# A change to a kernel

A Trainium2 kernel in Tile for eight cores. Each change is traced through the code before it is run; then its result is given, and at the end why.

## The inputs

From the reference program:

~~~python
kernel_name = 'mk_adaln_d1_jaxref_r4_593f93'
~~~

The reference program's inputs, by name, type and shape, before any split over the cores:

~~~text
L0_attn_hidden_states: bfloat16 [4, 512, 512]
L0_attn_q_w: bfloat16 [512, 512]
L0_attn_q_b: bfloat16 [512]
L0_attn_k_w: bfloat16 [512, 512]
L0_attn_k_b: bfloat16 [512]
L0_attn_v_w: bfloat16 [512, 512]
L0_attn_v_b: bfloat16 [512]
L0_attn_o_w: bfloat16 [512, 512]
L0_attn_o_b: bfloat16 [512]
L0_ffn_W1: bfloat16 [2048, 512]
L0_ffn_W2: bfloat16 [512, 2048]
L0_ffn_W3: bfloat16 [2048, 512]
L0_c: bfloat16 [4, 512]
L0_wmod: bfloat16 [512, 3072]
~~~

## The kernel

This version passes the check below.

~~~python
import ml_dtypes
import numpy as np
import concourse.bass as bass
import concourse.tile as tile
from concourse import mybir
from concourse.libnrt import PhysicalAddress, get_dma_mask_from_physical, logical_to_physical_core_id
BF = mybir.dt.bfloat16
F32 = mybir.dt.float32
ACTF = mybir.ActivationFunctionType
OP = mybir.AluOpType
P = 128
ET = mybir.EngineType
ALL = ("core_a", "core_b", "hbm")
def input_shard_spec():
    return {
        "L0_attn_hidden_states": (("core_a", "core_b"), "hbm", None),
        "L0_attn_q_w": (ALL, None),
        "L0_attn_k_w": (ALL, None),
        "L0_attn_v_w": (ALL, None),
        "L0_attn_o_w": (ALL, None),
        "L0_ffn_W1": (ALL, None),
        "L0_ffn_W2": (ALL, None),
        "L0_ffn_W3": (ALL, None),
        "L0_wmod": (None, ALL),
    }
def _hadamard(n):
    h = np.ones((1, 1))
    while h.shape[0] < n:
        h = np.block([[h, h], [h, -h]])
    return h
def _consts():
    c = np.zeros((P, 3 * P), np.float32)
    c[:, 0:P] = np.eye(P)
    c[:, P : 2 * P] = np.kron(np.eye(8), _hadamard(16))
    c[:, 2 * P : 3 * P] = _hadamard(P)
    return c.astype(ml_dtypes.bfloat16)
def kernel(tc: tile.TileContext, ins: dict, outs: list) -> None:
    nc = tc.nc
    with tc.manual_schedule(engines={ET.PE, ET.Activation, ET.DVE, ET.Pool, ET.SP}):
        _body(tc, nc, ins, outs)
def _rank_phys(arm, rank):
    return logical_to_physical_core_id(arm.logical - arm.logical % 8 + rank, arm.node_id_4)
def _route(src, dst, node):
    pa = PhysicalAddress.from_phys(dst, node_id=node)
    return {"pid": pa.pnc, "routing_id": pa.rid, "dma_engine_mask": get_dma_mask_from_physical(src, dst)}
def _body(tc, nc, ins, outs):
    out = outs[0]
    x_in = ins["L0_attn_hidden_states"][:, :, :].flatten_outer_dims()
    cst_d = nc.inline_tensor(_consts(), name="cst")
    groups = [list(range(8))]
    V, S, PE = nc.vector, nc.scalar, nc.tensor
    def after(inst, dep):
        tc.add_manual_dep(
            inst.ins,
            dep.ins.name,
            mybir.DependencyInfo(mybir.DependencyClass.Sync, mybir.DependencyReason.DATA),
            reason="late load",
        )
    with tc.sbuf_pool(name="sb", bufs=1) as sb, tc.psum_pool(name="ps", bufs=1) as ps:
        def T(shape, dt, name):
            return sb.tile(shape, dt, name=name)
        def tp(shape):
            return ps.tile(shape, BF, name="mm", tag="mm", bufs=5)
        def mm(shape):
            return ps.tile(shape, F32, name="mm", tag="mm", bufs=5)
        def res(shape):
            return ps.tile(shape, F32, name="res", tag="res", bufs=3)
        identt = T([P, P], BF, "identt")
        cst = T([P, 2 * P], BF, "cst")
        wk = T([64, 512], BF, "wk")
        wv = T([64, 512], BF, "wv")
        wq = T([64, 512], BF, "wq")
        wo = T([64, 512], BF, "wo")
        w1 = T([P, 2, 512], BF, "w1")
        w3 = T([P, 2, 512], BF, "w3")
        w2 = T([P, 8, P], BF, "w2")
        wm = T([P, 4, 384], BF, "wm")
        xt = T([P, 2, 512], BF, "xt")
        ct = T([4, 512], BF, "ct")
        qb4 = T([4, P], BF, "qb4")
        kbz = T([P, 512], BF, "kbz")
        obz = T([P, 512], BF, "obz")
        vbz = T([P, 512], BF, "vbz")
        tiny = T([1, 2], F32, "tiny")
        bd_r = T([P, 4, 4, 33], BF, "bd_r")
        warm = T([P, 512], BF, "warm")
        V.memset(tiny[:], 0.0)
        V.memset(bd_r[:], 0.0)
        V.memset(warm[:], 0.0)
        V.memset(kbz[:], 0.0)
        V.memset(vbz[:], 0.0)
        V.memset(obz[:], 0.0)
        nc.sync.dma_start(out=identt[:], in_=cst_d[:, 0:P])
        S.dma_start(out=ct[:], in_=ins["L0_c"][:, :])
        nc.gpsimd.dma_start(out=wk[:], in_=ins["L0_attn_k_w"][:, :])
        nc.gpsimd.dma_start(out=wm[:], in_=ins["L0_wmod"][:, :].rearrange("(k p) c -> p k c", p=P))
        nc.sync.dma_start(out=xt[:, 0, :], in_=x_in[0:P, :])
        nc.sync.dma_start(out=xt[:, 1, :], in_=x_in[P : 2 * P, :])
        nc.sync.dma_start(out=wv[:], in_=ins["L0_attn_v_w"][:, :])
        nc.sync.dma_start(out=kbz[0:1, :], in_=ins["L0_attn_k_b"][:].rearrange("(k p) -> k p", k=1))
        nc.sync.dma_start(out=qb4[:], in_=ins["L0_attn_q_b"][:].rearrange("(k p) -> k p", p=P))
        nc.sync.dma_start(out=wq[:], in_=ins["L0_attn_q_w"][:, :])
        nc.sync.dma_start(out=wo[:], in_=ins["L0_attn_o_w"][:, :])
        nc.sync.dma_start(out=vbz[0:1, :], in_=ins["L0_attn_v_b"][:].rearrange("(k p) -> k p", k=1))
        nc.sync.dma_start(out=obz[0:1, :], in_=ins["L0_attn_o_b"][:].rearrange("(k p) -> k p", k=1))
        ident = identt[:]
        bdh = cst[:, 0:P]
        h128 = cst[:, P : 2 * P]
        sel = T([P, P], BF, "sel")
        V.memset(sel[:], 0.0)
        V.memset(sel[0:1, :], 1.0)
        nhalf = T([P, 2], F32, "nhalf")
        V.memset(nhalf[:], -0.5)
        vaug = T([P, 2, 16, 33], BF, "vaug")
        V.memset(vaug[:, :, :, 32:33], 1.0)
        bd_l = T([P, 4, 4, 33], BF, "bd_l")
        V.memset(bd_l[:], 0.0)
        S.activation(tiny[:, 1:2], tiny[:, 0:1], ACTF.Silu)
        batch = V.snap(V.partition_id() // 2)
        wkT_l = T([P, 4, 64], BF, "wkT_l")
        wvT_l = T([P, 4, 64], BF, "wvT_l")
        wqT_l = T([P, 4, 64], BF, "wqT_l")
        woT_l = T([P, 4, 64], BF, "woT_l")
        w13T_l = [[T([P, 4, P], BF, f"w13T_l{a}{w}") for w in range(2)] for a in range(2)]
        w2T_l = T([P, 16, 64], BF, "w2T_l")
        mod_l = T([P, 3, 4], F32, "mod_l")
        ych = [(0, 0, 256), (0, 256, 512), (1, 0, 256), (1, 256, 512)]
        y_l = [T([P, hi - lo], BF, f"y_l{c}") for c, (t, lo, hi) in enumerate(ych)]
        wkT = T([P, 8, 4, 64], BF, "wkT")
        wvT = T([P, 8, 4, 64], BF, "wvT")
        wqT = T([P, 4, 8, 64], BF, "wqT")
        woT = T([P, 8, 4, 64], BF, "woT")
        w13T = [[T([P, 8, 4, P], BF, f"w13T{a}{w}") for w in range(2)] for a in range(2)]
        w2T = T([P, 8, 16, 64], BF, "w2T")
        mod_g = T([P, 8, 3, 4], F32, "mod_g")
        y_g = [T([P, 8, hi - lo], BF, f"y_g{c}") for c, (t, lo, hi) in enumerate(ych)]
        with tc.collective(
            replica_groups=groups,
            shared_outs=[t[:] for t in (wkT, wvT, wqT, woT, *w13T[0], *w13T[1], w2T, mod_g, bd_r, *y_g)],
            sems=15,
        ) as cc:
            sems = iter(cc.sems)
            def gather(dst, src, pat):
                s = next(sems)
                inc = cc.remote_dma_broadcast_einops(dst[:], src, remote_sem=s, repeat=pat)
                cc.wait_inc(s, inc, acquire=[dst[:]])
            def copy(eng, dst, src):
                return (V.tensor_copy if eng == 0 else S.copy)(dst, src)
            def prep4(nat, rows, dst, eng):
                pt = tp([P, 4, rows])
                for i in range(4):
                    PE.transpose(pt[:, i, :], nat[:, i * P : (i + 1) * P], ident[0:rows, 0:rows])
                src = pt[:] if len(dst.shape) == 3 else pt[:].rearrange("p a (w c) -> p w a c", w=2)
                return copy(eng, dst, src)
            def prep_tr(nat):
                pt = tp([P, 4, P])
                for i in range(4):
                    PE.transpose(pt[:, i, :], nat[:, i * P : (i + 1) * P], ident)
                return pt
            def fill(n):
                pf = mm([P, 512])
                for _ in range(n):
                    PE.matmul(pf[:], warm[:, 0:P], warm[:], start=True, stop=True)
            fill(4)
            ksem = next(sems)
            def k_gather(p0):
                return cc.remote_dma_broadcast_einops(wkT[p0 : p0 + 64], wkT_l[p0 : p0 + 64], remote_sem=ksem, repeat="R p a b -> S p R a b")
            st1 = T([P, 2, 6], F32, "st1")
            mv1 = T([P, 2, 2], F32, "mv1")
            rs1 = T([P, 2], F32, "rs1")
            n1 = T([P, 2, 512], BF, "n1")
            def ln_stat(src, t, st, mv, rs):
                V.bn_stats(st[:, t, :], src)
                V.bn_aggr(mv[:, t, :], st[:, t, :])
                V.tensor_scalar(rs[:, t : t + 1], mv[:, t, 1:2], 1e-5, None, OP.add)
                nc.gpsimd.tensor_tensor(rs[:, t : t + 1], rs[:, t : t + 1], nhalf[:, t : t + 1], OP.pow)
            def ln_apply(src, dst, t, mv, rs):
                return V.tensor_scalar(dst[:, t, :], src, mv[:, t, 0:1], rs[:, t : t + 1], OP.subtract, OP.mult)
            sc = T([4, 512], BF, "sc")
            S.activation(sc[:], ct[:], ACTF.Silu)
            S.activation(tiny[:, 1:2], tiny[:, 0:1], ACTF.Exp)
            scT = T([P, 4, 4], BF, "scT")
            pt = tp([P, 4, 4])
            for k in range(4):
                PE.transpose(pt[:, k, :], sc[:, k * P : (k + 1) * P], ident[0:4, 0:4])
            copy(0, scT[:], pt[:])
            prep4(wk, 64, wkT_l[:], 0)
            kinc = k_gather(0)
            fill(2)
            ln_stat(xt[:, 0, :], 0, st1, mv1, rs1)
            pm = mm([P, 3, 4])
            for j in range(3):
                for k in range(4):
                    PE.matmul(pm[:, j, :], wm[:, k, j * P : (j + 1) * P], scT[:, k, :], start=(k == 0), stop=(k == 3))
            copy(1, mod_l[:], pm[:])
            gather(mod_g, mod_l[:], "R p a b -> S p R a b")
            kinc += k_gather(64)
            cc.wait_inc(ksem, kinc, acquire=[wkT[:]])
            prep4(wv, 64, wvT_l[:], 1)
            prep4(wq, 64, wqT_l[:], 1)
            pks = [res([P, 512]) for _ in range(2)]
            for t in range(2):
                PE.matmul(pks[t][:], sel[:], kbz[:], start=True, stop=False)
            ln_stat(xt[:, 1, :], 1, st1, mv1, rs1)
            gather(wvT, wvT_l[:], "R p a b -> S p R a b")
            ln_apply(xt[:, 0, :], n1, 0, mv1, rs1)
            ln_apply(xt[:, 1, :], n1, 1, mv1, rs1)
            gather(wqT, wqT_l[:], "R p a c -> S p a R c")
            mod = T([P, 24], F32, "mod")
            mg = mod_g[:].rearrange("p r j b -> p (r j) b")
            V.tensor_copy(mod[:], mg[:, :, bass.ds(batch, 1)].rearrange("p a b -> p (a b)"))
            modv = mod[:].rearrange("p (c i) -> p c i", c=6)
            sc1 = T([P, 2, 4], F32, "sc1")
            V.tensor_scalar(sc1[:], modv[:, 1:5:3, :], 1.0, None, OP.add)
            def hT_tr(n_, t, nv):
                pts = [tp([P, nv, P]), tp([P, 4 - nv, P])]
                for i in range(4):
                    b_ = i >= nv
                    PE.transpose(pts[b_][:, i - b_ * nv, :], n_[:, t, i * P : (i + 1) * P], ident)
                return [pts[i >= nv][:, i - (i >= nv) * nv, :] for i in range(4)]
            def hT_ev(src, t, nv):
                last = None
                for i in range(4):
                    s, b = sc1[:, 0, i : i + 1], modv[:, 0, i : i + 1]
                    o = hT[:, i, t * P : (t + 1) * P]
                    if i >= nv:
                        last = S.activation(o, src[i], ACTF.Identity, bias=b, scale=s)
                    else:
                        V.tensor_scalar(o, src[i], s, b, OP.mult, OP.add)
                return last
            hT = T([P, 4, 256], BF, "hT")
            h0 = hT_tr(n1, 0, 2)
            fill(1)
            h1 = hT_tr(n1, 1, 3)
            hT_ev(h0, 0, 2)
            hT_ev(h1, 1, 3)
            fill(1)
            prep4(wo, 64, woT_l[:], 0)
            gather(woT, woT_l[:], "R p a c -> S p R a c")
            pt = tp([P, 4])
            PE.transpose(pt[:], qb4[:], ident[0:4, 0:4])
            gsel = T([P, 2, 4], F32, "gsel")
            gabs = T([P, 2, 4], F32, "gabs")
            gcol = T([P, 2, 4], BF, "gcol")
            gm = modv[:, 2:6:3, :]
            V.tensor_scalar(gsel[:], gm, 0.0, 0.5, OP.is_ge, OP.subtract)
            V.scalar_tensor_tensor(gabs[:], gm, -1.0, gm, OP.mult, OP.max)
            V.tensor_scalar(gabs[:], gabs[:], 0.25, 2.0, OP.max, OP.mult)
            V.tensor_tensor(gcol[:], gsel[:], gabs[:], OP.mult)
            qbc = T([P, 3, 4], F32, "qbc")
            V.tensor_scalar(qbc[:, 0, :], pt[:], -1.0, None, OP.mult)
            V.tensor_scalar(qbc[:, 1, :], pt[:], 1.0, None, OP.add)
            V.tensor_copy(qbc[:, 2, :], pt[:])
            gbc = [T([P, 512], BF if n == 0 else F32, f"gbc{n}") for n in range(3)]
            def gate_mm(n, alloc=mm):
                pg = alloc([P, 512])
                for i in range(4):
                    PE.matmul(pg[:, i * P : (i + 1) * P], gcol[:, n, i : i + 1].to_broadcast([P, P]), ident, start=True, stop=True)
                return pg
            kp = T([P, 2, 512], BF, "kp")
            ke = T([P, 2, 512], BF, "ke")
            pv = [mm([P, 512])]
            pqs = {}
            qpT = T([P, 4, 256], BF, "qpT")
            qe = T([P, 4, 256], BF, "qe")
            gob = T([P, 512], BF, "gob")
            wos = T([P, 4, 8, 64], BF, "wos")
            v16 = "p (h e) -> p h e"
            def k_mm(t):
                for i in range(4):
                    PE.matmul(pks[t][:], hT[:, i, t * P : (t + 1) * P], wkT[:, :, i, :], start=False, stop=(i == 3))
            def k_relu(t):
                return S.activation(ke[:, t, :], pks[t][:], ACTF.Relu, scale=-1.0)
            def k_exp(t):
                S.activation(ke[:, t, :], ke[:, t, :], ACTF.Exp, scale=-1.0)
            def k_max(t):
                V.scalar_tensor_tensor(kp[:, t, :], pks[t][:], 1.0, ke[:, t, :], OP.add, OP.max)
            def q_mm(m):
                pq = pqs[m] = mm([P, 256])
                for i in range(4):
                    PE.matmul(pq[:], wqT[:, i, 2 * m : 2 * m + 2, :].rearrange("p r c -> p (r c)"), hT[:, i, :], start=(i == 0), stop=(i == 3))
            def q_relu(m):
                S.activation(qe[:, m, :], pqs[m][:], ACTF.Relu, bias=qbc[:, 0, m : m + 1], scale=-1.0)
            def q_exp(m):
                S.activation(qe[:, m, :], qe[:, m, :], ACTF.Exp, scale=-1.0)
            def q_max(m):
                V.scalar_tensor_tensor(qpT[:, m, :], pqs[m][:], qbc[:, 1, m : m + 1], qe[:, m, :], OP.add, OP.max)
            def wos_scale(i):
                nc.gpsimd.tensor_tensor(wos[:, i], woT[:, :, i, :], gbc[0][:].rearrange("p (r c) -> p r c", c=64), OP.mult)
            def w13_gather(a, w):
                gather(w13T[a][w], w13T_l[a][w][:], "R p a b -> S p R a b")
            k_mm(0)
            late = k_relu(0)
            k_exp(0)
            for dst, src in (
                (w1[:], ins["L0_ffn_W1"][:, :].rearrange("(a p) i -> p a i", p=P)),
                (w3[:], ins["L0_ffn_W3"][:, :].rearrange("(a p) i -> p a i", p=P)),
                (cst[:], cst_d[:, P : 3 * P]),
                (w2[:], ins["L0_ffn_W2"][:, :].flatten().rearrange("(g p f) -> p g f", p=P, f=P)),
            ):
                after(nc.sync.dma_start(out=dst, in_=src), late)
            k_mm(1)
            k_relu(1)
            k_exp(1)
            PE.matmul(pv[0][:], sel[:], vbz[:], start=True, stop=False)
            pg = gate_mm(0, res)
            for i in range(4):
                PE.matmul(pv[0][:], hT[:, i, 0:P], wvT[:, :, i, :], start=False, stop=(i == 3))
            S.copy(vaug[:, 0, :, 0:32], pv[0][:].rearrange(v16, e=32))
            k_max(0)
            V.tensor_copy(gbc[0][:], pg[:])
            k_max(1)
            q_mm(0)
            q_relu(0)
            q_exp(0)
            wos_scale(0)
            for h in range(2):
                hs = slice(256 * h, 256 * h + 256)
                pvh = mm([P, 256])
                PE.matmul(pvh[:], sel[:], vbz[:, hs], start=True, stop=False)
                for i in range(4):
                    PE.matmul(pvh[:], hT[:, i, P : 2 * P], wvT[:, 4 * h : 4 * h + 4, i, :], start=False, stop=(i == 3))
                copy(h, vaug[:, 1, 8 * h : 8 * h + 8, 0:32], pvh[:].rearrange(v16, e=32))
            q_max(0)
            V.tensor_tensor(gob[:], gbc[0][:], obz[:], OP.mult)
            q_mm(1)
            q_relu(1)
            pkv = [res([P, 2, 132]) for _ in range(2)]
            for g in range(4):
                for t in range(2):
                    PE.matmul(pkv[g // 2][:, g % 2, :], kp[:, t, g * P : (g + 1) * P], vaug[:, t, 4 * g : 4 * g + 4, :], start=(t == 0), stop=(t == 1))
            for j in range(4):
                sl = slice(32 * j, 32 * j + 32)
                for hf in range(2):
                    copy(hf, bd_l[sl, j, 2 * hf : 2 * hf + 2, :], pkv[hf][sl, :, 33 * j : 33 * j + 33])
            kvsem = next(sems)
            for arm in tc.SwitchCoreId([ET.Pool], n=256):
                rank = arm.logical % 8
                rt = _route(_rank_phys(arm, rank), _rank_phys(arm, rank ^ 1), arm.node_id_4)
                for j in range(4):
                    sl = slice(32 * j, 32 * j + 32)
                    cc.remote_dma(bd_r[sl, j], bd_l[sl, j], remote_sem=kvsem, **rt)
                cc.wait_inc(kvsem, 4 * rt["dma_engine_mask"].bit_count(), acquire=[bd_r[:]])
            q_mm(2)
            q_mm(3)
            q_exp(1)
            q_relu(2)
            q_exp(2)
            q_max(1)
            V.tensor_scalar(qe[:, 3, :], pqs[3][:], qbc[:, 2, 3:4], 0.0, OP.add, OP.min)
            S.activation(qe[:, 3, :], qe[:, 3, :], ACTF.Exp)
            q_max(2)
            q_max(3)
            wos_scale(1)
            prep4(w1[:, 0, :], P, w13T_l[0][0][:], 1)
            w13_gather(0, 0)
            wos_scale(2)
            wos_scale(3)
            po0 = res([P, 512])
            po1 = [res([P, 256]) for _ in range(2)]
            halves = [(slice(256 * h, 256 * h + 256), slice(4 * h, 4 * h + 4)) for h in range(2)]
            S.activation(tiny[:, 1:2], tiny[:, 0:1], ACTF.Silu)
            at = T([P, 2, 512], BF, "at")
            atT = T([P, 4, 256], BF, "atT")
            zr = T([P, 2, 16], F32, "zr")
            pas = {}
            def attn_mm(t, hf):
                pa = pas[t, hf] = mm([P, 8, 33])
                for g in range(2):
                    gg = 2 * hf + g
                    for b, bd in enumerate((bd_l, bd_r)):
                        PE.matmul(pa[:, 4 * g : 4 * g + 4, :], qpT[:, gg, t * P : (t + 1) * P], bd[:, :, gg, :], start=(b == 0), stop=(b == 1))
            def attn_norm(t, hf):
                pa, z = pas[t, hf], zr[:, t, 8 * hf : 8 * hf + 8]
                V.tensor_scalar(z, pa[:, :, 32], 1e-6, None, OP.add)
                V.reciprocal(z, z)
                V.tensor_tensor(
                    at[:, t, 256 * hf : 256 * hf + 256].rearrange("p (h e) -> p h e", e=32),
                    pa[:, :, 0:32],
                    z.unsqueeze(2).to_broadcast([P, 8, 32]),
                    OP.mult,
                )
            def res_mm(t, h=None):
                p, dsl = (po0, slice(0, 512)) if t == 0 else (po1[h], halves[h][0])
                PE.matmul(p[:], ident, xt[:, t, dsl], start=True, stop=False)
                PE.matmul(p[:], sel[:], gob[:, dsl], start=False, stop=False)
            attn_mm(0, 0)
            attn_mm(1, 0)
            res_mm(0)
            res_mm(1, 0)
            attn_mm(0, 1)
            attn_mm(1, 1)
            res_mm(1, 1)
            for t in range(2):
                for hf in range(2):
                    attn_norm(t, hf)
            pts = [tp([P, 4, P]) for _ in range(2)]
            def at_tr(t):
                for i in range(4):
                    PE.transpose(pts[t][:, i, :], at[:, t, i * P : (i + 1) * P], ident)
                S.copy(atT[:, :, t * P : (t + 1) * P], pts[t][:])
            def o_mm0(rng):
                for i in rng:
                    PE.matmul(po0[:], atT[:, i, 0:P], wos[:, i], start=False, stop=(i == 3))
            u = T([P, 1024], BF, "u")
            at_tr(0)
            prep4(w3[:, 0, :], P, w13T_l[0][1][:], 1)
            w13_gather(0, 1)
            p10 = prep_tr(w1[:, 1, :])
            o_mm0(range(2))
            at_tr(1)
            S.copy(w13T_l[1][0][:], p10[:])
            w13_gather(1, 0)
            o_mm0(range(2, 4))
            for h, (dsl, rsl) in enumerate(halves):
                for i in range(4):
                    PE.matmul(po1[h][:], atT[:, i, P : 2 * P], wos[:, i, rsl, :], start=False, stop=(i == 3))
            pus = [mm([P, 512]) for _ in range(2)]
            for c in range(2):
                for g in range(4):
                    PE.matmul(pus[c][:, g * P : (g + 1) * P], w2[:, 4 * c + g, :], bdh, start=True, stop=True)
            p11 = prep_tr(w3[:, 1, :])
            S.copy(w13T_l[1][1][:], p11[:])
            w13_gather(1, 1)
            for c in range(2):
                copy(1, u[:, 512 * c : 512 * c + 512], pus[c][:])
            for c in range(2):
                pw = mm([P, 32, 16])
                PE.matmul(pw[:], h128, u[:, 512 * c : 512 * c + 512], start=True, stop=True)
                S.mul(w2T_l[:].rearrange("p h d -> p d h")[:, 32 * c : 32 * c + 32, :], pw[:], 2048.0 ** -0.5)
            pg = gate_mm(1)
            n2 = T([P, 2, 512], BF, "n2")
            st2 = T([P, 2, 2, 6], F32, "st2")
            mv2 = T([P, 2, 2], F32, "mv2")
            rs2 = T([P, 2], F32, "rs2")
            nm2 = T([P, 2], F32, "nm2")
            h2T = T([P, 4, 256], BF, "h2T")
            x2g = T([P, 2, 512], BF, "x2g")
            def rstd2(t):
                V.tensor_scalar(rs2[:, t : t + 1], mv2[:, t, 1:2], 1e-5, None, OP.add)
                nc.gpsimd.tensor_tensor(rs2[:, t : t + 1], rs2[:, t : t + 1], nhalf[:, t : t + 1], OP.pow)
            def negmr(t):
                V.scalar_tensor_tensor(nm2[:, t : t + 1], mv2[:, t, 0:1], -1.0, rs2[:, t : t + 1], OP.mult, OP.mult)
            def h2_tr(t, nv):
                pts = [tp([P, nv, P]), tp([P, 4 - nv, P])]
                for i in range(4):
                    b_ = i >= nv
                    PE.transpose(pts[b_][:, i - b_ * nv, :], n2[:, t, i * P : (i + 1) * P], ident)
                return [pts[i >= nv][:, i - (i >= nv) * nv, :] for i in range(4)]
            def h2_ev(src, t, i, eng):
                s, b = sc1[:, 1, i : i + 1], modv[:, 3, i : i + 1]
                o = h2T[:, i, t * P : (t + 1) * P]
                if eng:
                    S.activation(o, src[i], ACTF.Identity, bias=b, scale=s)
                else:
                    V.tensor_scalar(o, src[i], s, b, OP.mult, OP.add)
            V.bn_stats(st2[:, 0, 0, :], po0[:])
            V.bn_aggr(mv2[:, 0, :], st2[:, 0, 0, :])
            rstd2(0)
            for h in range(2):
                V.bn_stats(st2[:, 1, h, :], po1[h][:])
            negmr(0)
            S.activation(n2[:, 0, :], po0[:], ACTF.Identity, bias=nm2[:, 0:1], scale=rs2[:, 0:1])
            V.bn_aggr(mv2[:, 1, :], st2[:, 1])
            rstd2(1)
            V.tensor_copy(gbc[1][:], pg[:])
            fill(2)
            h0 = h2_tr(0, 3)
            negmr(1)
            V.tensor_scalar(n2[:, 1, 0:256], po1[0][:], mv2[:, 1, 0:1], rs2[:, 1:2], OP.subtract, OP.mult)
            S.activation(n2[:, 1, 256:512], po1[1][:], ACTF.Identity, bias=nm2[:, 1:2], scale=rs2[:, 1:2])
            for i in range(4):
                h2_ev(h0, 0, i, i // 3)
            h1 = h2_tr(1, 2)
            for i in range(4):
                h2_ev(h1, 1, i, i // 2)
            gather(w2T, w2T_l[:], "R p a b -> S p R a b")
            hid = T([P, 16, 256], BF, "hid")
            sl_ = [T([P, 256], BF, f"silu{i}") for i in range(3)]
            order = [(a, r) for a in range(2) for r in range(8)]
            def up_mm(pu, a, r, sl):
                for w in range(2):
                    for i in range(4):
                        PE.matmul(pu[:, w, sl], w13T[a][w][:, r, i, :], h2T[:, i, sl], start=(i == 0), stop=(i == 3))
            head = [mm([P, 2, 256]) for _ in range(2)]
            for t in range(2):
                for n in range(2):
                    up_mm(head[n], *order[n], slice(t * P, (t + 1) * P))
            for n, (a, r) in enumerate(order):
                j = 2 * r + a
                if n < 2:
                    pu = head[n]
                else:
                    pu = mm([P, 2, 256])
                    up_mm(pu, a, r, slice(0, 256))
                s = sl_[n % 3]
                S.activation(s[:], pu[:, 0, :], ACTF.Silu)
                V.tensor_tensor(hid[:, j, :], s[:], pu[:, 1, :], OP.mult)
                if n < 8:
                    ps_ = slice(64 * n, 64 * n + 64)
                    V.reciprocal(gbc[2][:, ps_], gbc[1][:, ps_])
                if n == 8:
                    V.tensor_tensor(x2g[:, 0, :], po0[:], gbc[2][:], OP.mult)
                if n in (9, 10):
                    ds_ = halves[n - 9][0]
                    V.tensor_tensor(x2g[:, 1, ds_], po1[n - 9][:], gbc[2][:, ds_], OP.mult)
            for c, (t, lo, hi) in enumerate(ych):
                acc = res([P, hi - lo])
                PE.matmul(acc[:], ident, x2g[:, t, lo:hi], start=True, stop=False)
                for n, (a, r) in enumerate(order):
                    j = 2 * r + a
                    PE.matmul(acc[:], hid[:, j, t * P : (t + 1) * P], w2T[:, lo // 64 : hi // 64, j, :], start=False, stop=(n == 15))
                V.tensor_tensor(y_l[c][:], acc[:], gbc[1][:, lo:hi], OP.mult)
            ysems = [next(sems) for _ in ych]
            for arm in tc.SwitchCoreId([ET.Pool], n=256):
                rank = arm.logical % 8
                src, dst = _rank_phys(arm, rank), _rank_phys(arm, 0)
                for c in range(len(ych)):
                    cc.remote_dma(y_g[c][:, rank, :], y_l[c][:], remote_sem=ysems[c], **_route(src, dst, arm.node_id_4))
                if rank == 0:
                    inc = sum(_route(_rank_phys(arm, r), dst, arm.node_id_4)["dma_engine_mask"].bit_count() for r in range(8))
                    for c in range(len(ych)):
                        cc.wait_inc(ysems[c], inc, acquire=[y_g[c][:]])
        ov = out[:, :, :].flatten_outer_dims().rearrange("(r t p) d -> t p r d", t=2, p=P)
        with tc.If(nc.sync.partition_id() == 0):
          for c, (t, lo, hi) in enumerate(ych):
            nc.sync.dma_start(out=ov[t][:, :, lo:hi], in_=y_g[c][:])
~~~

## The check

Each version is built for the chip and then run in the instruction-level simulator with its race detector on. The run must end, and the outputs must be finite and agree with the reference within bounds. A version can fail by a data race, a semaphore race, a deadlock, NaN or inf, wrong values, a read of memory that it has not written, or a refusal by the build. The simulator fills memory that was never written with NaN and refuses most reads of bytes that still belong to an earlier tile. Tile gives a tile its slot at its first write; tiles of one tag take their slots in the order in which the code first writes them, while other ready work may be reordered; a deadlock over slots is found when the kernel is built.

## Change 1, to the kernel above

~~~diff
--- before.py
+++ after.py
@@ -314,6 +314,7 @@
             q_relu(0)
             q_exp(0)
             wos_scale(0)
+            wos_scale(1)
             for h in range(2):
                 hs = slice(256 * h, 256 * h + 256)
                 pvh = mm([P, 256])
@@ -343,23 +344,22 @@
                 cc.wait_inc(kvsem, 4 * rt["dma_engine_mask"].bit_count(), acquire=[bd_r[:]])
             q_mm(2)
             q_mm(3)
+            pw1 = prep_tr(w1[:, 0, :])
+            V.tensor_scalar(qe[:, 2, :], pqs[2][:], qbc[:, 2, 2:3], 0.0, OP.add, OP.min)
             q_exp(1)
-            q_relu(2)
-            q_exp(2)
+            S.activation(qe[:, 2, :], qe[:, 2, :], ACTF.Exp)
+            q_relu(3)
+            q_exp(3)
             q_max(1)
-            V.tensor_scalar(qe[:, 3, :], pqs[3][:], qbc[:, 2, 3:4], 0.0, OP.add, OP.min)
-            S.activation(qe[:, 3, :], qe[:, 3, :], ACTF.Exp)
             q_max(2)
-            q_max(3)
-            wos_scale(1)
-            prep4(w1[:, 0, :], P, w13T_l[0][0][:], 1)
-            w13_gather(0, 0)
             wos_scale(2)
             wos_scale(3)
             po0 = res([P, 512])
             po1 = [res([P, 256]) for _ in range(2)]
             halves = [(slice(256 * h, 256 * h + 256), slice(4 * h, 4 * h + 4)) for h in range(2)]
-            S.activation(tiny[:, 1:2], tiny[:, 0:1], ACTF.Silu)
+            S.copy(w13T_l[0][0][:], pw1[:])
+            w13_gather(0, 0)
+            S.activation(tiny[:, 1:2], tiny[:, 0:1], ACTF.Sqrt)
             at = T([P, 2, 512], BF, "at")
             atT = T([P, 4, 256], BF, "atT")
             zr = T([P, 2, 16], F32, "zr")
@@ -370,14 +370,18 @@
                     gg = 2 * hf + g
                     for b, bd in enumerate((bd_l, bd_r)):
                         PE.matmul(pa[:, 4 * g : 4 * g + 4, :], qpT[:, gg, t * P : (t + 1) * P], bd[:, :, gg, :], start=(b == 0), stop=(b == 1))
-            def attn_norm(t, hf):
-                pa, z = pas[t, hf], zr[:, t, 8 * hf : 8 * hf + 8]
-                V.tensor_scalar(z, pa[:, :, 32], 1e-6, None, OP.add)
-                V.reciprocal(z, z)
+            def z_of(t, hf):
+                return zr[:, t, 8 * hf : 8 * hf + 8]
+            def z_recip(hf):
+                for t in range(2):
+                    V.tensor_scalar(z_of(t, hf), pas[t, hf][:, :, 32], 1e-6, None, OP.add)
+                for t in range(2):
+                    V.reciprocal(z_of(t, hf), z_of(t, hf))
+            def at_mul(t, hf):
                 V.tensor_tensor(
                     at[:, t, 256 * hf : 256 * hf + 256].rearrange("p (h e) -> p h e", e=32),
-                    pa[:, :, 0:32],
-                    z.unsqueeze(2).to_broadcast([P, 8, 32]),
+                    pas[t, hf][:, :, 0:32],
+                    z_of(t, hf).unsqueeze(2).to_broadcast([P, 8, 32]),
                     OP.mult,
                 )
             def res_mm(t, h=None):
@@ -386,49 +390,44 @@
                 PE.matmul(p[:], sel[:], gob[:, dsl], start=False, stop=False)
             attn_mm(0, 0)
             attn_mm(1, 0)
+            z_recip(0)
+            q_max(3)
             res_mm(0)
             res_mm(1, 0)
             attn_mm(0, 1)
             attn_mm(1, 1)
             res_mm(1, 1)
-            for t in range(2):
-                for hf in range(2):
-                    attn_norm(t, hf)
-            pts = [tp([P, 4, P]) for _ in range(2)]
+            pg = gate_mm(1)
+            at_mul(0, 0)
+            z_recip(1)
+            at_mul(0, 1)
+            at_mul(1, 0)
+            at_mul(1, 1)
             def at_tr(t):
-                for i in range(4):
-                    PE.transpose(pts[t][:, i, :], at[:, t, i * P : (i + 1) * P], ident)
-                S.copy(atT[:, :, t * P : (t + 1) * P], pts[t][:])
+                pt = tp([P, 4, P])
+                for i in range(4):
+                    PE.transpose(pt[:, i, :], at[:, t, i * P : (i + 1) * P], ident)
+                S.copy(atT[:, :, t * P : (t + 1) * P], pt[:])
             def o_mm0(rng):
                 for i in rng:
                     PE.matmul(po0[:], atT[:, i, 0:P], wos[:, i], start=False, stop=(i == 3))
             u = T([P, 1024], BF, "u")
             at_tr(0)
-            prep4(w3[:, 0, :], P, w13T_l[0][1][:], 1)
+            prep4(w3[:, 0, :], P, w13T_l[0][1][:], 0)
             w13_gather(0, 1)
-            p10 = prep_tr(w1[:, 1, :])
-            o_mm0(range(2))
+            V.tensor_copy(gbc[1][:], pg[:])
+            prep4(w1[:, 1, :], P, w13T_l[1][0][:], 0)
+            w13_gather(1, 0)
             at_tr(1)
-            S.copy(w13T_l[1][0][:], p10[:])
-            w13_gather(1, 0)
-            o_mm0(range(2, 4))
-            for h, (dsl, rsl) in enumerate(halves):
-                for i in range(4):
-                    PE.matmul(po1[h][:], atT[:, i, P : 2 * P], wos[:, i, rsl, :], start=False, stop=(i == 3))
+            o_mm0(range(4))
             pus = [mm([P, 512]) for _ in range(2)]
             for c in range(2):
                 for g in range(4):
                     PE.matmul(pus[c][:, g * P : (g + 1) * P], w2[:, 4 * c + g, :], bdh, start=True, stop=True)
+            for h, (dsl, rsl) in enumerate(halves):
+                for i in range(4):
+                    PE.matmul(po1[h][:], atT[:, i, P : 2 * P], wos[:, i, rsl, :], start=False, stop=(i == 3))
             p11 = prep_tr(w3[:, 1, :])
-            S.copy(w13T_l[1][1][:], p11[:])
-            w13_gather(1, 1)
-            for c in range(2):
-                copy(1, u[:, 512 * c : 512 * c + 512], pus[c][:])
-            for c in range(2):
-                pw = mm([P, 32, 16])
-                PE.matmul(pw[:], h128, u[:, 512 * c : 512 * c + 512], start=True, stop=True)
-                S.mul(w2T_l[:].rearrange("p h d -> p d h")[:, 32 * c : 32 * c + 32, :], pw[:], 2048.0 ** -0.5)
-            pg = gate_mm(1)
             n2 = T([P, 2, 512], BF, "n2")
             st2 = T([P, 2, 2, 6], F32, "st2")
             mv2 = T([P, 2, 2], F32, "mv2")
@@ -436,13 +435,18 @@
             nm2 = T([P, 2], F32, "nm2")
             h2T = T([P, 4, 256], BF, "h2T")
             x2g = T([P, 2, 512], BF, "x2g")
-            def rstd2(t):
-                V.tensor_scalar(rs2[:, t : t + 1], mv2[:, t, 1:2], 1e-5, None, OP.add)
-                nc.gpsimd.tensor_tensor(rs2[:, t : t + 1], rs2[:, t : t + 1], nhalf[:, t : t + 1], OP.pow)
+            epsc = T([P, 1], F32, "epsc")
+            nc.gpsimd.memset(epsc[:], 1e-5)
+            def std2(t):
+                S.activation(rs2[:, t : t + 1], mv2[:, t, 1:2], ACTF.Sqrt, bias=epsc[:])
+            def u_copy(c):
+                S.copy(u[:, 512 * c : 512 * c + 512], pus[c][:])
+            def w2_mul(c):
+                S.mul(w2T_l[:].rearrange("p h d -> p d h")[:, 32 * c : 32 * c + 32, :], pws[c][:], 2048.0 ** -0.5)
             def negmr(t):
                 V.scalar_tensor_tensor(nm2[:, t : t + 1], mv2[:, t, 0:1], -1.0, rs2[:, t : t + 1], OP.mult, OP.mult)
             def h2_tr(t, nv):
-                pts = [tp([P, nv, P]), tp([P, 4 - nv, P])]
+                pts = [tp([P, n, P]) for n in (nv, 4 - nv) if n]
                 for i in range(4):
                     b_ = i >= nv
                     PE.transpose(pts[b_][:, i - b_ * nv, :], n2[:, t, i * P : (i + 1) * P], ident)
@@ -456,25 +460,32 @@
                     V.tensor_scalar(o, src[i], s, b, OP.mult, OP.add)
             V.bn_stats(st2[:, 0, 0, :], po0[:])
             V.bn_aggr(mv2[:, 0, :], st2[:, 0, 0, :])
-            rstd2(0)
+            u_copy(0)
+            std2(0)
+            u_copy(1)
+            pws = [mm([P, 32, 16]) for _ in range(2)]
+            for c in range(2):
+                PE.matmul(pws[c][:], h128, u[:, 512 * c : 512 * c + 512], start=True, stop=True)
+            V.reciprocal(rs2[:, 0:1], rs2[:, 0:1])
+            negmr(0)
+            S.activation(n2[:, 0, :], po0[:], ACTF.Identity, bias=nm2[:, 0:1], scale=rs2[:, 0:1])
             for h in range(2):
                 V.bn_stats(st2[:, 1, h, :], po1[h][:])
-            negmr(0)
-            S.activation(n2[:, 0, :], po0[:], ACTF.Identity, bias=nm2[:, 0:1], scale=rs2[:, 0:1])
             V.bn_aggr(mv2[:, 1, :], st2[:, 1])
-            rstd2(1)
-            V.tensor_copy(gbc[1][:], pg[:])
-            fill(2)
-            h0 = h2_tr(0, 3)
-            negmr(1)
-            V.tensor_scalar(n2[:, 1, 0:256], po1[0][:], mv2[:, 1, 0:1], rs2[:, 1:2], OP.subtract, OP.mult)
-            S.activation(n2[:, 1, 256:512], po1[1][:], ACTF.Identity, bias=nm2[:, 1:2], scale=rs2[:, 1:2])
+            std2(1)
+            w2_mul(0)
+            V.tensor_copy(w13T_l[1][1][:], p11[:])
+            V.reciprocal(rs2[:, 1:2], rs2[:, 1:2])
+            w13_gather(1, 1)
+            h0 = h2_tr(0, 2)
             for i in range(4):
-                h2_ev(h0, 0, i, i // 3)
-            h1 = h2_tr(1, 2)
-            for i in range(4):
-                h2_ev(h1, 1, i, i // 2)
+                h2_ev(h0, 0, i, i // 2)
+            for h in range(2):
+                hs = halves[h][0]
+                V.tensor_scalar(n2[:, 1, hs], po1[h][:], mv2[:, 1, 0:1], rs2[:, 1:2], OP.subtract, OP.mult)
+            w2_mul(1)
             gather(w2T, w2T_l[:], "R p a b -> S p R a b")
+            S.activation(tiny[:, 1:2], tiny[:, 0:1], ACTF.Silu)
             hid = T([P, 16, 256], BF, "hid")
             sl_ = [T([P, 256], BF, f"silu{i}") for i in range(3)]
             order = [(a, r) for a in range(2) for r in range(8)]
@@ -482,13 +493,19 @@
                 for w in range(2):
                     for i in range(4):
                         PE.matmul(pu[:, w, sl], w13T[a][w][:, r, i, :], h2T[:, i, sl], start=(i == 0), stop=(i == 3))
-            head = [mm([P, 2, 256]) for _ in range(2)]
-            for t in range(2):
-                for n in range(2):
-                    up_mm(head[n], *order[n], slice(t * P, (t + 1) * P))
+            head = [mm([P, 2, 256])]
+            up_mm(head[0], *order[0], slice(0, P))
+            h1 = h2_tr(1, 4)
+            for i in range(4):
+                h2_ev(h1, 1, i, 0)
+            for n in (1, 2):
+                head.append(mm([P, 2, 256]))
+                up_mm(head[n], *order[n], slice(0, P))
+            for n in range(3):
+                up_mm(head[n], *order[n], slice(P, 2 * P))
             for n, (a, r) in enumerate(order):
                 j = 2 * r + a
-                if n < 2:
+                if n < 3:
                     pu = head[n]
                 else:
                     pu = mm([P, 2, 256])
~~~

### Trace

1. The hunks in order.
- `wos_scale(1)` moves up, directly behind `wos_scale(0)` (Pool; `woT`, `gbc[0]`).
- `pw1 = prep_tr(w1[:, 0, :])` is a new early "mm" tile. The ELU forms of m=2 and m=3 swap, `q_max(3)` moves later, and the dummy Silu becomes Sqrt.
- `attn_norm` splits into `z_recip` and `at_mul`. `gate_mm(1)` moves up.
- `at_tr` takes its own tile. Two `prep4` evacuations move to VectorE. `pus` goes before the po1 matmuls.
- `rstd2` becomes `std2` (Sqrt with `epsc` bias) plus `V.reciprocal`. The `u` and `w2T_l` evacuations move, and `negmr(1)` and a fill go.
- `h2_tr` may make one tile. The head grows from two to three tiles, with `h1` transposed between.

2. Does the "mm" tag (5 slots) lock up? First writes on PE, numbered from pv[0]: pv0=1, pq0=2, pvh=3,4, pq1=5, pq2=6, pq3=7, pw1=8, pas00=9, pas10=10, pas01=11, pas11=12, pg=13, at_tr0=14, w3 half=15, w1 half=16, at_tr1=17, pus=18,19, p11=20, pws=21,22, h0=23,24, head0=25, h1=26, head1=27, head2=28, loop from 29. Tile n is counted here as needing the tiles up to n-5 released, which is enough to leave one of the 5 slots free.

3. First trips. Tile 6 needs the `S.copy` of pv0, tile 7 needs `q_max(0)`, and tiles 8 and 9 need the two pvh copies; all are issued earlier. Tile 10 needs `q_max(1)`, which on VectorE precedes `z_recip(0)`, the first reader of tile 10. Tile 11 needs `q_max(2)`, also before `z_recip(0)`. Tile 12 needs `q_max(3)`, which stands behind `z_recip(0)`; that needs only tiles 9 and 10, already written by PE. No cycle here.

4. Middle. Tile 13 needs `S.copy(w13T_l[0][0][:], pw1[:])`, which on ScalarE waits only for `q_exp(3)` and earlier work. Tile 14 needs `at_mul(0, 0)`, ahead of `z_recip(1)`. Its transposes need `at_mul(0, 1)`, behind `z_recip(1)`, whose inputs 11 and 12 are already produced. Tiles 15, 16, 17 need `at_mul(1, 0)`, `(0, 1)`, `(1, 1)`; all precede the VectorE copies of 15 and 16. Tile 18 needs `V.tensor_copy(gbc[1][:], pg[:])`, between those copies. Tile 19 needs the ScalarE copy of 14; tile 20 the VectorE copy of 15.

5. Late trips. Tiles 21 and 22 need the copies of 16 and 17. Their data need `u_copy(0)` and `u_copy(1)`, with `std2(0)` between. `std2(0)` waits for `bn_aggr` of po0, and PE finished `o_mm0(range(4))` before `pus`. Tiles 23 and 24 need those u copies. Tile 25 needs `V.tensor_copy(w13T_l[1][1][:], p11[:])`, which follows bn_aggr of po1 only. Tile 26 needs `w2_mul(0)`, issued before `h2_ev(h0, ...)`. Tile 27 needs `w2_mul(1)`, behind the ScalarE evacuations of h0, which PE wrote earlier. Tiles 28 and 29 need the h0 evacuations; tiles 30 and 31 need h1's evacuation and head0's Silu and product. Thereafter each step frees one. The slot cycle question closes.

6. "res" tag, 3 slots: pks0, pks1, gate 0's pg, pkv0, pkv1, po0, po1[0], po1[1]. po0 follows pg's copy to `gbc[0]`; po1[0] and po1[1] follow the bd_l copies. The last `acc` tiles follow the `x2g` reads at n = 8, 9, 10, as before. Closed.

7. Is the new q arithmetic right? For m=2: `qe = min(pq + b, 0)`, then Exp, then max with `pq + (b+1)`. For m=3: `relu(-pq - b)`, then Exp with scale -1. Both give exp(min(z,0)), and `qbc` columns 0, 1, 2 hold -b, 1+b, b. `attn_mm(t, 1)` reads `qpT` groups 2 and 3, and `q_max(3)` is written ahead of it in the code, so the dependency is recorded.

8. Is `z` complete before use? `z_recip(hf)` writes both t slices. `at_mul(0, 0)` follows `z_recip(0)`; the other hf=1 products follow `z_recip(1)`. Each `zr` slice is 8 wide at `8 * hf`, disjoint. All four `at_mul` calls exist.

9. Normalisation: `S.activation(rs2..., mv2[:, t, 1:2], ACTF.Sqrt, bias=epsc[:])` gives sqrt(var+1e-5). The Trainium skill states that an activation computes func(scale*in+bias) and takes a per-partition bias; `epsc` is [P, 1], filled by Pool's memset in SBUF before the first reader. `V.reciprocal` then precedes `negmr(0)` and the t=0 Identity. For t=1 both halves use `OP.subtract, OP.mult` with mv2 and rs2 after the reciprocal, so the absent `negmr(1)` has no reader. The skill warns of loose Sqrt accuracy but measures at most 58 ULP in [1,2), negligible beside bf16.

10. Could `epsc` on Pool wait behind something that needs it? Earlier Pool work includes the gathers of w13T[0][0], [0][1], [1][0]. Their sources come from ScalarE's copy of pw1 and VectorE's copies of 15 and 16, all ahead of `std2(0)`, in the same order on each core. `w13_gather(1, 1)` comes after the memset. No ring.

11. Semaphores: ksem, mod, wv, wq, wo, kvsem, four w13, w2T, four ysems: 15, matching `sems=15`. Each keeps its own counter, and each gather still follows its source's write.

12. `h2_tr(1, 4)`: the comprehension gives one tile [P, 4, P], and `pts[i >= 4]` is always pts[0]. With nv=2 at t=0, `i // 2` gives h0a to VectorE and h0b to ScalarE alone. Every i is evacuated.

13. Head groups: `up_mm(head[n], ..., slice(0, P))`, then slice P to 2P later, in one bank. Per the Trainium skill a first matmul clears bits over the whole bank but keeps data. Each group of four has ended before the next start, and columns are disjoint, so no partial sum is lost. order[0..2] use a=0, whose two gathers are waited. The loop's `n < 3` matches `len(head) == 3`.

14. po0 and po1 keep their open groups alone in their banks: `gate_mm(1)` and `pus` are other tiles. Hid, x2g and gbc[1] reads follow their writes. Moved `wos_scale(1)` needs `gbc[0]`, copied before `wos_scale(0)`, and the waited woT.

15. Weighing: no step leaves a fault. The riskiest new access is tile 12, pas11, whose slot, by the count of step 2, hangs on the delayed `q_max(3)`; it closes because `z_recip(0)` before it reads only `pas[t, 0]`, already issued by PE. The forecast is a pass.

Verdict before the run: it passes the check (chance of passing: 87 in 100).

### Result

The version passed the check.

## Why change 1 passed

A near version read memory that it had not written, or went out of bounds:

~~~text
concourse.bass_interp.WorkerFailure: Worker process crashed during simulation: 1 (exit code 1), 2 (exit code 1), 4 (exit code 1), 5 (exit code 1), 6 (exit code 1), 7 (exit code 1), 8 (exit code 1)
Worker 1 raised RuntimeError: Attempt to read data for sbuf tensor u_1758 (id: 82) accessed memory that's uninitialized
(The other workers' errors are in this exception's `raised`, and on stderr.)
~~~

From that version to this one:

~~~diff
--- before.py
+++ after.py
@@ -429,7 +429,4 @@
                     PE.matmul(po1[h][:], atT[:, i, P : 2 * P], wos[:, i, rsl, :], start=False, stop=(i == 3))
             p11 = prep_tr(w3[:, 1, :])
-            pws = [mm([P, 32, 16]) for _ in range(2)]
-            for c in range(2):
-                PE.matmul(pws[c][:], h128, u[:, 512 * c : 512 * c + 512], start=True, stop=True)
             n2 = T([P, 2, 512], BF, "n2")
             st2 = T([P, 2, 2, 6], F32, "st2")
@@ -467,4 +464,7 @@
             std2(0)
             u_copy(1)
+            pws = [mm([P, 32, 16]) for _ in range(2)]
+            for c in range(2):
+                PE.matmul(pws[c][:], h128, u[:, 512 * c : 512 * c + 512], start=True, stop=True)
             V.reciprocal(rs2[:, 0:1], rs2[:, 0:1])
             negmr(0)
~~~

The change splits one block in two. The copies into `u` and the H128 matmuls used to stand together; now the copies are `u_copy(0)` and `u_copy(1)`, called on either side of `std2(0)`. The place most easily broken is therefore `PE.matmul(pws[c][:], h128, u[:, 512 * c : 512 * c + 512], ...)`.

This version writes it after `u_copy(1)`, so both halves of `u` have an earlier writer. Tile tracks dependencies from the order in which the code issues accesses, so it makes TensorE wait for both ScalarE copies.

The near version issued the same two matmuls directly after `p11 = prep_tr(w3[:, 1, :])`, before either copy. `u` is a `T` tile that nothing else writes, so the read had no earlier write to wait for. The message says this: "sbuf tensor u_1758 (id: 82) accessed memory that's uninitialized". The message names `u`, and the move of those three lines is the whole difference, so the pair is well pinned.

The move leaves the "mm" first-write order alone: in both versions the `pws` tiles come after `p11` and before `h0`.

The rule comes from the check's text and the message for the read, and from Tile's program-order tracking for the missing wait. What the near version would give on a chip is not run.

The trace in hindsight. The forecast was right. Step 5 decided it: "Their data need `u_copy(0)` and `u_copy(1)`, with `std2(0)` between". It used that order for slots and did not ask whether both writers are issued before the first read of `u`; step 15 named `pas11` as the riskiest access instead.

Step 5 is false in "which follows bn_aggr of po1 only". On VectorE the copy of `p11` also stands behind `V.reciprocal(rs2[:, 0:1], rs2[:, 0:1])`, which waits for `std2(0)` on ScalarE, and behind `negmr(0)`. No cycle follows, since `std2(0)` waits only on work already issued.

The recount agrees: 28 "mm" tiles from `pv[0]` up to `head2`, and 15 semaphores. The pass settles the slot order, at the build, and, in the simulator, the Sqrt form's accuracy.

To carry over. When a change splits a producer-consumer block into helpers called at scattered places, find for each moved read the issued call, not the `def`, that writes those bytes earlier in the code.
